# A change to a kernel

A Trainium2 kernel in raw Bass for eight cores. Each change is traced through the code before it is run; then its result is given, and at the end why.

## The inputs

The reference program's inputs, by name, type and shape, before any split over the cores:

~~~text
L0_attn_u: float32 [8, 1024, 512]
L0_attn_in_w: float32 [512, 1536]
L0_attn_in_b: float32 [1536]
L0_attn_short_w: float32 [1536, 3]
L0_attn_short_b: float32 [1536]
L0_attn_mlp_w1: float32 [3, 64]
L0_attn_mlp_b1: float32 [64]
L0_attn_mlp_w2: float32 [64, 64]
L0_attn_mlp_b2: float32 [64]
L0_attn_mlp_w3: float32 [64, 64]
L0_attn_mlp_b3: float32 [64]
L0_attn_mlp_wo: float32 [64, 512]
L0_attn_freq: float32 [1, 64]
L0_attn_filt_bias: float32 [512]
L0_attn_out_w: float32 [512, 512]
L0_attn_out_b: float32 [512]
L0_ffn_router_w: float32 [16, 512]
L0_ffn_router_b: float32 [16]
L0_ffn_w1: float32 [2048, 512]
L0_ffn_b1: float32 [2048]
L0_ffn_w2: float32 [512, 2048]
L0_ffn_b2: float32 [512]
~~~

## The kernel

This version passes the check below. Parts that the changes do not touch are left out, as marked.

~~~python
from contextlib import ExitStack
import numpy as np
import concourse.bass as bass
from concourse import mybir
F32 = mybir.dt.float32
F16 = mybir.dt.float16
ALU = mybir.AluOpType
ACT = mybir.ActivationFunctionType
AX_X = mybir.AxisListType.X
P = 128
NCORES, L, D = 8, 1024, 512
NI, FILT = 3 * D, 64
KD = D // P
NG = D // P
NJ = NI // P
NT = L // P
HF = 512
NCH, NTT = L // HF, HF // P
HID, NE, TOPK = 2048, 16, 4
EPS = 1e-5
NHALF, W = 2, D // 2
GH = NG // NHALF
# ... lines 23 to 28 stand in the diff
SW, SK, SV, SY = 64.0, 64.0, 64.0, 64.0
ORDER = (8, 4, 9, 5, 10, 6, 11, 7, 0, 1, 2, 3)
def build(nc, a, out):
    ctx = ExitStack()
    with ctx:
        def sb(name, offset, shape, dt):
            return nc.alloc_sbuf_tensor_at(name, shape, dt, offset=offset)
        def sem(name):
            return ctx.enter_context(nc.semaphore(name))
        def wait(eng, s, n):
            if n > 0:
                eng.wait_ge(s, n)
        K = 1024
        XS = 384
        XT = XS + 16 * K
        INW = XT + 16 * K
        R56 = INW + 24 * K
        FM = R56 + 24 * K + 64
        IM = FM + 12800
        KH = IM + 12800
        X0 = KH + 34 * K
        KS = X0 + 16 * K
        VX = KS + 16 * K
        Z32 = VX + 16 * K
        ZHL = Z32 + 16 * K
        END = ZHL + 16 * K
        assert END <= 224 * K
        x_sb = sb("x_sb", XS, [P, NT, D], F32)
        xt_hi, xt_lo = (sb(n, XT + 8 * K * i, [P, KD, L], F16) for i, n in enumerate(("xt_hi", "xt_lo")))
        inw_hi, inw_lo = (sb(n, INW + 12 * K * i, [P, KD, NI], F16) for i, n in enumerate(("inw_hi", "inw_lo")))
# ... lines 59 to 66 stand in the diff
        x0 = sb("x0", X0, [P, NG, L], F32)
        ks = sb("ks", KS, [P, NHALF, NT, W], F32)
        xs = sb("xs", KS, [P, NHALF, NT, W], F32)
        xn = [sb(f"xn{i}", VX + 2 * K * i, [P, D], F32) for i in range(4)]
        vx = sb("vx", VX, [P, NG, L], F32)
        f_a, f_n, f_r, f_h = (sb(n, Z32 + 2 * K * i, [P, HF], F32) for i, n in enumerate(("f_a", "f_n", "f_r", "f_h")))
        zt_w1 = sb("zt_w1", ZHL, [3, L + FILT], F32)
        zt, fw1 = zt_w1[:, 0:L], zt_w1[:, L:L + FILT]
# ... lines 75 to 91 stand in the diff
        yconv = sb("yconv", R56 + 8 * K, [P, NT, GH, P], F32)
        g_at = (FM, XT)
        g_hi = [sb(f"g_hi{h}", g_at[h], [P, GH, L], F16) for h in range(NHALF)]
        g_lo = [sb(f"g_lo{h}", g_at[h] + 4 * K, [P, GH, L], F16) for h in range(NHALF)]
        wst = [sb(f"wst{i}", at, [P, 1024], F32) for i, at in enumerate(
            (XT + 8 * K, XT + 12 * K, FM + 8 * K, IM + 4 * K, KH + 8 * K, KH + 12 * K))]
        w1_hi, w1_lo = (sb(n, INW + 16 * K * i, [P, KD, HID], F16) for i, n in enumerate(("w1_hi", "w1_lo")))
        ow_hi, ow_lo = (sb(n, R56 + 16 * K + 4 * K * i, [P, KD, D], F16) for i, n in enumerate(("ow_hi", "ow_lo")))
        w2_hi, w2_lo = (sb(n, KH + 16 * K * i, [P, NE, D], F16) for i, n in enumerate(("w2_hi", "w2_lo")))
        xres = sb("xres", ZHL, [P, NT, D], F32)
        ht_hi = [sb(f"ht_hi{m}", X0 + 8 * K * m, [P, KD, HF], F16) for m in range(NCH)]
        ht_lo = [sb(f"ht_lo{m}", X0 + 8 * K * m + 4 * K, [P, KD, HF], F16) for m in range(NCH)]
        NHB = 4
        hid_hi = [sb(f"hid_hi{i}", KS + 2 * K * i, [P, HF], F16) for i in range(NHB)]
        hid_lo = [sb(f"hid_lo{i}", KS + 2 * K * i + K, [P, HF], F16) for i in range(NHB)]
        xn2 = [sb(f"xn2_{i}", KS + 8 * K + 2 * K * i, [P, D], F32) for i in range(2)]
# ... lines 108 to 133 left out
        ps = ctx.enter_context(nc.psum_tensor("ps", [P, 8 * HF], F32))
# ... lines 135 to 138 left out
        x_in = [sem(f"x_in{t}") for t in range(NT)]
        const_in, filt_in, decay_in, fwd_in, inv_in = (sem(n) for n in ("const_in", "filt_in", "decay_in", "fwd_in",
                                                                      "inv_in"))
        inw_in = [sem(f"inw_in{k}") for k in range(KD)]
        eps_d, pad0, tabs = sem("eps_d"), sem("pad0"), sem("tabs")
        st_d, ag_d, sd_d, rs_d, nm_d, xn_d, go = (sem(n) for n in ("st_d", "ag_d", "sd_d", "rs_d", "nm_d", "xn_d", "go"))
        xt_t, xt_h, xt_l = sem("xt_t"), sem("xt_h"), sem("xt_l")
        sw_set = sem("sw_set")
        inw_s, inw_h, inw_l = sem("inw_s"), sem("inw_h"), sem("inw_l")
        f_mm, f_dve, f_sin, k_mm, k_tap, k_fb = (sem(n) for n in ("f_mm", "f_dve", "f_sin", "k_mm", "k_tap", "k_fb"))
# ... lines 149 to 157 stand in the diff
        w_h, w_l = sem("w_h"), sem("w_l")
        b1_in, b1_s, sm_in, rw_h, rw_l, w_s = (sem(n) for n in ("b1_in", "b1_s", "sm_in", "rw_h", "rw_l", "w_s"))
        xr_in = [sem(f"xr_in{t}") for t in range(NT)]
        ob_in, xr_b, xr_b2 = sem("ob_in"), sem("xr_b"), sem("xr_b2")
        op_mm, x1_d, st2, ag2, sd2, rs2, xn_2 = (sem(n) for n in ("op_mm", "x1_d", "st2", "ag2", "sd2", "rs2", "xn_2"))
        ht_t, ht_h, ht_l = sem("ht_t"), sem("ht_h"), sem("ht_l")
        ro_mm, ro_ev, tk, pk_d = (sem(n) for n in ("ro_mm", "ro_ev", "tk", "pk_d"))
        f1, f2, h_r, h_h, h_l, o_d, o_st = (sem(n) for n in ("f1", "f2", "h_r", "h_h", "h_l", "o_d", "o_st"))
        ND, NP_ = 13, 8
        NDI, NPI = 21, 9
        ODD_SUMS = (0, 2, 4, 6, 8, 12)
        X_BANK = (0, 1, 2, 3, 0, 1, 7, 6)
# ... lines 170 to 197 left out
        def wait_piece_room(eng, i):
# ... lines 199 to 203 left out
            if i == OW_N + 1:
                eng.wait_ge(pt_d, NHALF * NPAIR)
# ... lines 206 to 210 left out
        B_RO, B_XT, B_HID, B_ACC = (7, 2), 2, (0, 1, 3), 4
        OP_BANK, FIRST_XT = (0, 1, 6, 7, 4, 5, 2, 3), (0, 1, 6, 7)
        def tile_at(what, e):
            t, rest = divmod(e - PLAN[what], 2)
# ... lines 215 to 217 left out
        def _(sp):
            for t in range(NT):
                sp.dma_start(x_sb[:, t, :], a["x"][t * P:(t + 1) * P, :]).then_inc(x_in[t], 16)
# ... lines 221 to 228 stand in the diff
                if i == OW_N:
                    sp.wait_ge(up_mm, NJ)
                if i == OW_N + 2:
                    sp.wait_ge(fw_mm, 4 * NPAIR)
                if i == OW_N + 3:
                    sp.wait_ge(iv_mm, 2 * NG)
                if i >= OW_N + NST:
# ... lines 236 to 243 stand in the diff
            for t in range(NT):
                sp.dma_start(xres[:, t, :], a["x"][t * P:(t + 1) * P, :]).then_inc(xr_in[t], 16)
            for dst, name in ((out_b, "out_b"), (b2, "b2")):
                sp.dma_start(dst[:, :], a[name].partition_broadcast(P)).then_inc(ob_in, 16)
            load_piece(OW_N + 3)
            sp.wait_ge(ib_d, 2 * NDI)
            sp.wait_ge(ib_p, 2 * NPI)
            sp.dma_start(rw_f[:, :, :], a["rwt"].rearrange("(k p) n -> p k n", p=P)).then_inc(sm_in, 16)
            sp.dma_start(rb[:, :], a["rb"].partition_broadcast(P)).then_inc(sm_in, 16)
            sp.dma_start(restart[:, :], a["restart"].partition_broadcast(P)).then_inc(sm_in, 16)
            for i in range(OW_N + NST, NW):
                load_piece(i)
            for n in range(NT):
                m, t = divmod(n, NTT)
                sp.wait_ge(o_d, (m * NE + NE - 1) * NTT + t + 1)
                sp.dma_start(out[n * P:(n + 1) * P, :], xres[:, n, :]).then_inc(o_st, 16)
            sp.wait_ge(o_st, 16 * NT)
        @block.tensor
        def _(pe):
            mm = nc.tensor.matmul
            def mm3(o, s, m, start, stop):
                mm(o, s[0], m[0], start=start, stop=False)
                mm(o, s[0], m[1], start=False, stop=False)
                return mm(o, s[1], m[0], start=False, stop=stop)
            def filter_layer(n):
                if n:
                    pe.wait_ge(f_sin, n)
                for c in range(2):
                    cs = slice(FILT * c, FILT * (c + 1))
                    if n == 0:
                        last = mm(bank(6)[cs, :], fw1[:, :], zt[:, c * HF:(c + 1) * HF], start=True, stop=True)
                    else:
                        last = mm(bank(6)[cs, :], (fw2, fw3)[n - 1][cs, :], f_h[cs, :], start=True, stop=True)
                last.then_inc(f_mm, 1)
            def transpose_x(t):
# ... lines 279 to 284 left out
                for k in range(KD):
                    last = nc.tensor.transpose(bank(X_BANK[t])[:, k * P:(k + 1) * P], xn[t % 4][:, k * P:(k + 1) * P],
                                               ident[:, :])
                last.then_inc(xt_t, 1)
            def project_part(s, k, halves=range(2)):
                j, b = ORDER[s], up_bank(s)
                js = slice(j * P, (j + 1) * P)
                for c in halves:
                    cs = slice(c * HF, (c + 1) * HF)
                    last = mm3(bank(b + c), (inw_hi[:, k, js], inw_lo[:, k, js]), (xt_hi[:, k, cs], xt_lo[:, k, cs]),
                               k == 0, k == KD - 1)
                if k == KD - 1 and 1 in halves:
                    last.then_inc(up_mm, 1)
            def project(s):
                if s == NJ - 1:
                    pe.wait_ge(pt_d, 2 * NPAIR - 1)
                else:
                    wait(pe, up_ev, s - 1)
                for k in range(KD):
                    project_part(s, k)
            def taps(j):
                pe.wait_ge(xt_l, min(j + 5, NT))
                wait(pe, k_tap, j - 3)
                c, q = divmod(j, NT // 2)
                cs = slice(FILT * c, FILT * (c + 1))
                mm(bank(TAP_BANK[j % 4]), f_h[cs, q * P:(q + 1) * P], fwo[cs, :], start=True, stop=True).then_inc(k_mm, 1)
            def transpose_vx(h, r):
                pe.wait_ge(vx_p, GH * (h + 1))
                if h == 0:
                    pe.wait_ge(k_ev, 3 + r)
                else:
                    pe.wait_ge(k_ev, 7 + r)
                for j in range(4):
                    for g in range(GH):
                        at = pair_bank(r) * HF + j * W + g * P
                        last = nc.tensor.transpose(ps[:, at:at + P],
# ... lines 321 to 356 stand in the diff
                b = 2 + 2 * (i % 2)
                cs = slice(gi * P, (gi + 1) * P)
                for k in range(4):
                    pos = 4 * c + k
# ... lines 361 to 369 stand in the diff
            pe.wait_ge(const_in, 16)
            for t in range(4):
                transpose_x(t)
# ... lines 373 to 386 left out
            for s in range(2):
                for k in range(KD):
                    pe.wait_ge(inw_h, k + 1)
                    pe.wait_ge(inw_l, k + 1)
# ... lines 391 to 397 stand in the diff
            for r in range(2):
                transpose_vx(0, r)
            for s in range(5, 8):
                project(s)
            for n in range(NPAIR, 2 * NPAIR):
# ... lines 403 to 408 left out
            for n in range(2 * NPAIR + 2, 3 * NPAIR):
                forward(n)
            project(9)
            for n in range(3 * NPAIR, 3 * NPAIR + 2):
                forward(n)
# ... lines 414 to 420 stand in the diff
            project(NJ - 1)
            for i in range(5, 8):
                inverse(i)
            def out_high(n, g):
                h, gi = divmod(g, GH)
                high = g_hi[h][:, gi, n * P:(n + 1) * P]
                mm(bank(OP_BANK[n]), high, ow_hi[:, g, :], start=g == 0, stop=False)
                mm(bank(OP_BANK[n]), high, ow_lo[:, g, :], start=False, stop=False)
            def out_low(n, g):
                h, gi = divmod(g, GH)
                last = mm(bank(OP_BANK[n]), g_lo[h][:, gi, n * P:(n + 1) * P], ow_hi[:, g, :],
                          start=False, stop=g == NG - 1)
                if g == NG - 1:
                    last.then_inc(op_mm, 1)
            def transpose_h(m, t, b):
                n = m * NTT + t
                pe.wait_ge(xn_2, n + 1)
                if b == B_XT:
                    wait(pe, ht_h, n)
                    wait(pe, ht_l, n)
# ... lines 441 to 443 left out
                for k in range(KD):
                    last = nc.tensor.transpose(bank(b)[:, k * P:(k + 1) * P], xn2[t % 2][:, k * P:(k + 1) * P],
                                               ident[:, :])
                last.then_inc(ht_t, 1)
            def route(m):
                pe.wait_ge(ht_h, (m + 1) * NTT)
                pe.wait_ge(ht_l, (m + 1) * NTT)
                for t in range(NTT):
                    ts = slice(t * P, (t + 1) * P)
                    for k in range(KD):
                        last = mm3(bank(B_RO[m])[:, t * NE:(t + 1) * NE], (ht_hi[m][:, k, ts], ht_lo[m][:, k, ts]),
                                   (rw_hi[:, k, :], rw_lo[:, k, :]), k == 0, k == KD - 1)
                last.then_inc(ro_mm, 1)
            def mlp_in(n, first=0, end=NTT):
                m, e = divmod(n, NE)
                es, ts = slice(e * P, (e + 1) * P), slice(first * P, end * P)
                wait(pe, h_r, n - 2)
# ... lines 461 to 467 left out
                for k in range(KD):
                    last = mm3(bank(B_HID[n % 3])[:, ts], (w1_hi[:, k, es], w1_lo[:, k, es]),
                               (ht_hi[m][:, k, ts], ht_lo[m][:, k, ts]), k == 0, k == KD - 1)
                if end == NTT:
                    last.then_inc(f1, 1)
# ... lines 473 to 536 left out
        def _(act):
            fn = nc.scalar.activation
# ... lines 539 to 542 left out
            def norm_x(t):
                act.wait_ge(nm_d, t // 4 + 1)
                wait(act, xt_t, t - 3)
# ... lines 546 to 551 left out
            def sine(n):
                act.wait_ge(f_dve, 6 * n + 6)
                fn(f_h[:, :], f_r[:, :], ACT.Sin).then_inc(f_sin, 1)
            def split_inw(k):
                act.wait_ge(inw_s, k + 1)
                fn(inw_hi[:, k, :], inw_f[:, k, :], ACT.Copy).then_inc(inw_h, 1)
            def evacuate(s):
                j = ORDER[s]
                src = bank(up_bank(s), 2)
                act.wait_ge(up_mm, s + 1)
                if s < NJ - 1:
                    if s >= 4:
                        act.wait_ge(cv_2, s - 3 if s < 6 else s - 1)
                    fn(up_of(s)[:, :], src, ACT.Identity, bias=in_b[:, j:j + 1], scale=1.0 / SW)
                else:
                    act.wait_ge(up_mm, NJ)
                    for k in range(2):
                        fn(up_last[k][:, :], src, ACT.Identity, bias=tap_bias[k][:, j:j + 1],
                           scale=tap_scale[k][:, j:j + 1])
                g = j % NG
                if j < NG:
                    act.wait_ge(k_tap, NT)
                    if g == NG // 2:
                        act.wait_ge(py_d, 2)
                    acc = x0[:, g, :]
                else:
                    wait(act, vx_p, g - 1)
                    acc = (acc_x1, acc_v)[j // NG - 1][g % 2][:, :]
                fn(acc, src, ACT.Identity, bias=t1_bias[:, j:j + 1], scale=t1_scale[:, j:j + 1]).then_inc(up_ev, 1)
            def take_vx(h, r):
                act.wait_ge(vx_t, 2 * h + r + 1)
                act.wait_ge(bf_d, ND * (h + 1))
# ... lines 584 to 618 stand in the diff
                h, gi = divmod(g, GH)
                act.wait_ge(g_d, g + 1)
                act.wait_ge(fw_mm, 4 * NPAIR)
                if h:
                    act.wait_ge(cv_2, NJ)
                fn(g_hi[h][:, gi, :].rearrange("p (j q) -> p j q", j=NT), yconv[:, :, gi, :], ACT.Copy).then_inc(g_h, 1)
            def split_w(i):
                wait_piece_room(act, i)
                at, turn = place(i)
                act.wait_ge(w_in[at], 16 * turn)
                fn(staged(i), staged(i), ACT.Copy, scale=SW).then_inc(w_s, 1)
                act.wait_ge(w_s, i + 1)
                fn(piece_parts(i)[0], staged(i), ACT.Copy).then_inc(w_h, 1)
# ... lines 632 to 654 left out
            for k in range(2, KD):
                split_inw(k)
            act.wait_ge(tabs, 8)
# ... lines 658 to 703 stand in the diff
            for i in range(5, 7):
                take_iv(i)
            split_g(0)
            take_iv(7)
# ... lines 708 to 716 left out
            def hidden(n):
                act.wait_ge(f1, n + 1)
                wait(act, h_l, n - 1)
                fn(relu[n % 2][:, :], bank(B_HID[n % 3]), ACT.Relu, bias=b1[:, n % NE:n % NE + 1]).then_inc(h_r, 1)
                act.wait_ge(h_r, n + 1)
                wait(act, f2, (n - NHB + 1) * NTT)
                fn(hid_hi[n % NHB][:, :], relu[n % 2][:, :], ACT.Copy).then_inc(h_h, 1)
            act.wait_ge(sm_in, 16 * 3)
            fn(rw_hi[:, :, :], rw_f[:, :, :], ACT.Copy, scale=SW).then_inc(rw_h, 1)
# ... lines 726 to 750 left out
        def _(dve):
            v = nc.vector
            tt, stt = v.tensor_tensor, v.scalar_tensor_tensor
# ... lines 754 to 785 left out
            def filter_layer(n):
# ... lines 787 to 791 left out
                v.tensor_scalar(f_n[:, :], f_n[:, :], ROUND, None, ALU.subtract).then_inc(f_dve, 1)
                dve.wait_ge(f_dve, 6 * n + 3)
                wait(dve, f_sin, n)
                stt(f_r[:, :], f_n[:, :], -TWO_PI_HI, f_a[:, :], ALU.mult, ALU.add).then_inc(f_dve, 1)
                dve.wait_ge(f_dve, 6 * n + 4)
                stt(f_r[:, :], f_n[:, :], -TWO_PI_LO, f_r[:, :], ALU.mult, ALU.add).then_inc(f_dve, 1)
# ... lines 798 to 804 left out
            def short_conv(s):
                j = ORDER[s]
                g = j % NG
                acc = x0[:, g, :] if j < NG else (acc_x1, acc_v)[j // NG - 1][g % 2][:, :]
                dve.wait_ge(up_ev, s + 1)
                stt(acc[:, 1:], up_of(s)[:, 0:L - 1], short_w[:, 3 * j + 1:3 * j + 2], acc[:, 1:], ALU.mult, ALU.add) \
                    .then_inc(cv_1, 1)
                dve.wait_ge(cv_1, s + 1)
                stt(acc[:, 2:], up_of(s)[:, 0:L - 2], short_w[:, 3 * j:3 * j + 1], acc[:, 2:], ALU.mult, ALU.add) \
                    .then_inc(cv_2, 1)
            def take_taps(j):
                dve.wait_ge(k_mm, j + 1)
                tt(ks[:, :, j, :], bank(TAP_BANK[j % 4]).rearrange("p (h c) -> p h c", h=NHALF),
                   decay[:, j, :].rearrange("p (h c) -> p h c", h=NHALF), ALU.mult).then_inc(k_tap, 1)
            def butterfly(tr, between=None):
                at = ND * tr
# ... lines 821 to 824 left out
                odd = t_m[:, 0:6, :].rearrange("p (r s) w -> p s r w", r=2)[:, 1:3, :, :]
                ends = t_m[:, 6:10, :].rearrange("p (r s) w -> p s r w", r=2)
                at_2, at_6 = FREQ.index(2), FREQ.index(6)
                f73 = slice(FREQ.index(7), FREQ.index(1), -2)
                def done(inst):
                    inst.then_inc(bf_d, 1)
                if tr == 0:
                    dve.wait_ge(k_fb, 2)
                elif tr >= 2:
                    dve.wait_ge(xs_ev, 2 * (tr - 1))
                done(tt(m13, x[:, 1:4, :], x[:, 7:4:-1, :], ALU.subtract))
                done(tt(n13, x[:, 1:4, :], x[:, 7:4:-1, :], ALU.add))
                dve.wait_ge(bf_d, at + 2)
                done(stt(plus, m2n2, C2, x[:, 0:5:4, :], ALU.mult, ALU.add))
                done(stt(minus, m2n2, -C2, x[:, 0:5:4, :], ALU.mult, ALU.add))
                dve.wait_ge(bf_d, at + 4)
                done(stt(m2n2, m3n1, TAN, m1n3, ALU.mult, ALU.add))
# ... lines 842 to 874 stand in the diff
                dve.wait_ge(fw_mm, n + 1)
                if i == 0:
                    dve.wait_ge(k_ev, 2 * NPAIR)
                    dve.wait_ge(kn_d, 4)
                    dve.wait_ge(vx_t, 2)
                if i == 3:
                    dve.wait_ge(vx_t, 4)
                wait(dve, py_d, i - 1)
                for k in range(2):
                    spec = spec_k[:, 2 * p:2 * p + 2, k:k + 1, hs].to_broadcast([P, 2, 2, W])
                    last = tt(prod(i)[k][:, :, :, :], x, spec, ALU.mult)
                    last.then_inc(pt_1, 1)
                dve.wait_ge(pt_1, 2 * i + 2)
                if p == 0:
                    last = tt(prod(i)[0][0:1, 0, 1, :], x[0:1, 0, 1, :], nyq_k[0:1, hs], ALU.mult)
# ... lines 890 to 900 stand in the diff
            filter_layer(0)
            stats_x(1)
            filter_layer(1)
# ... lines 904 to 910 left out
            for j in range(NT):
# ... lines 912 to 928 left out
                if j == 5:
                    dve.wait_ge(tabs, 4)
                    taps_w = short_w.rearrange("p (j k) -> p k j", k=3)
                    for k, shift in enumerate((1, 0)):
                        v.tensor_scalar(tap_scale[k][:, :], taps_w[:, shift, :], 1.0 / SW, None, ALU.mult).then_inc(tabs, 1)
                        tt(tap_bias[k][:, :], in_b, taps_w[:, shift, :], ALU.mult).then_inc(tabs, 1)
# ... lines 935 to 945 stand in the diff
            nyquist(0)
# ... lines 947 to 973 stand in the diff
                dve.wait_ge(cv_2, NJ - NG + g + 1)
                y = yconv[:, :, gi, :]
                stt(y, y, SY / L, x0[:, g, :].rearrange("p (j q) -> p j q", j=NT), ALU.mult, ALU.mult).then_inc(g_d, 1)
            def split_g(g):
                h, gi = divmod(g, GH)
                dve.wait_ge(g_h, g + 1)
                g_parts = [v[h][:, gi, :].rearrange("p (j q) -> p j q", j=NT) for v in (g_lo, g_hi)]
                tt(g_parts[0], yconv[:, :, gi, :], g_parts[1], ALU.subtract) \
                    .then_inc(g_l, 1)
            def inverse_butterfly(h):
                at, base = NDI * h, NPI * h
# ... lines 985 to 993 left out
                def done(inst):
                    inst.then_inc(ib_d, 1)
                C_, D_, PV, UQ, W1_, W3_, E0 = 0, 1, 2, 4, 6, 7, 8
                S17, D17, S35, D35, A, B = ODD_SUMS
                d17s35, d35s17 = slice(D17, S35 + 2, 3), slice(D35, S17, -5)
                dve.wait_ge(iv_ev, 4 * (h + 1))
                if h == 0:
# ... lines 1001 to 1009 stand in the diff
                dve.wait_ge(ib_d, at + 4)
                done(tt(e(slice(E0, E0 + 4, 3)), e(slice(C_, C_ + 2)), x[:, FREQ.index(4), :, :], ALU.add))
                done(tt(e(slice(E0 + 1, E0 + 3)), e(slice(C_, C_ + 2)), x[:, FREQ.index(4), :, :], ALU.subtract))
                done(tt(e(W1_), e(UQ), e(PV + 1), ALU.subtract))
                done(tt(e(W3_), e(UQ), e(PV + 1), ALU.add))
                dve.wait_ge(ib_p, base + 4)
                done(stt(o(slice(A + 1, B + 1, 3)), o(d35s17), TAN, o(d17s35), ALU.mult, ALU.add))
                done(stt(o(slice(A + 3, B + 3, 3)), o(d17s35), -TAN, o(d35s17), ALU.mult, ALU.add))
                dve.wait_ge(ib_d, at + 8)
                wait(dve, g_l, GH * h)
                wait(dve, g_h, GH * h)
# ... lines 1021 to 1024 left out
                dve.wait_ge(ib_d, at + 10)
                dve.wait_ge(ib_p, base + NPI - 1)
                done(tt(o(slice(3, 6)), o(slice(A + 1, A + 4)), o(slice(B, B + 3)), ALU.add))
                dve.wait_ge(ib_d, at + 15)
# ... lines 1029 to 1042 left out
            def residual(m, t, b):
# ... lines 1044 to 1047 left out
                stt(x1, bank(b), 1.0 / (SY * SW), x1, ALU.mult, ALU.add).then_inc(x1_d, 1)
# ... lines 1049 to 1051 left out
            def norm_h(m, t):
                n = m * NTT + t
                wait(dve, ht_t, n - 1)
                v.tensor_scalar(xn2[t % 2][:, :], xres[:, n, :], mv2[:, 2 * n:2 * n + 1], rs2_t[:, n:n + 1],
                                ALU.subtract, ALU.mult).then_inc(xn_2, 1)
# ... lines 1057 to 1061 left out
            def top4(m):
                def by_tile(x):
                    return x[:, :].rearrange("p (t e) -> p t e", t=NTT)
                at = 6 * m
# ... lines 1066 to 1069 left out
                for t in range(NTT):
                    last = v.max(top8[:, 8 * t:8 * t + 8], lg[:, t * NE:(t + 1) * NE])
# ... lines 1072 to 1154 left out
        def _(pool):
            g_ = nc.gpsimd
            tt, stt = g_.tensor_tensor, g_.scalar_tensor_tensor
            def product(g):
# ... lines 1159 to 1161 left out
                tt(vx[:, g, :], acc_v[g % 2][:, :], acc_x1[g % 2][:, :], ALU.mult).then_inc(vx_p, 1)
            def butterfly(tr):
                at = NP_ * tr
                x = (ks, ks, xs, xs)[tr][:, tr % 2, :, :]
                A, B = t_ab[:, 0:4, :], t_ab[:, 4:8, :]
                def done(inst):
                    inst.then_inc(bf_p, 1)
                if tr == 0:
# ... lines 1170 to 1172 left out
                elif tr >= 2:
                    pool.wait_ge(xs_ev, 2 * (tr - 1))
                wait(pool, bf_d, ND * tr)
# ... lines 1176 to 1187 stand in the diff
                acc = x0[:, NG - 1, :]
                pool.wait_ge(up_ev, NJ)
# ... lines 1190 to 1208 stand in the diff
                S17, D17, S35, D35, A, B = ODD_SUMS
                def o(n):
                    return o_t[:, n, :]
                def done(inst):
                    inst.then_inc(ib_p, 1)
                pool.wait_ge(iv_ev, 4 * (h + 1))
                if h:
                    pool.wait_ge(ib_d, NDI * h)
                f1_, f3_, f5_, f7_ = (x[:, FREQ.index(f), :, :] for f in (1, 3, 5, 7))
                done(tt(o_t[:, S17:S17 + 2, :], f1_, f7_, ALU.add))
                done(tt(o_t[:, D17:D17 + 2, :], f1_, f7_, ALU.subtract))
                done(tt(o_t[:, S35:S35 + 2, :], f3_, f5_, ALU.add))
                done(tt(o_t[:, D35:D35 + 2, :], f3_, f5_, ALU.subtract))
                pool.wait_ge(ib_p, at + 4)
                done(tt(o(A), o(S17), o(S35), ALU.add))
                done(tt(o(A + 2), o(S17), o(S35), ALU.subtract))
                done(tt(o(B + 1), o(D17 + 1), o(D35 + 1), ALU.add))
                done(tt(o(B + 3), o(D17 + 1), o(D35 + 1), ALU.subtract))
                pool.wait_ge(ib_p, at + NPI - 1)
                pool.wait_ge(ib_d, NDI * h + 10)
                done(tt(o(slice(0, 3)), o(slice(A + 1, A + 4)), o(slice(B, B + 3)), ALU.subtract))
            def split_w(i):
                pool.wait_ge(w_h, i + 1)
                hi, lo = piece_parts(i)
                tt(lo, staged(i), hi, ALU.subtract).then_inc(w_l, 1)
# ... lines 1234 to 1238 left out
            def split_inw(k):
                pool.wait_ge(inw_h, k + 1)
                tt(inw_lo[:, k, :], inw_f[:, k, :], inw_hi[:, k, :], ALU.subtract).then_inc(inw_l, 1)
            for k in range(KD - 1):
                scale_inw(k)
            for k in range(2):
                split_inw(k)
            scale_inw(KD - 1)
# ... lines 1247 to 1265 stand in the diff
            last_conv()
            odd_inverse(1)
            for i in range(1, OW_N):
# ... lines 1269 to 1294 left out
def layouts(x):
# ... lines 1296 to 1300 left out
    return {
# ... lines 1302 to 1311 left out
        "rb": np.concatenate([x["L0_ffn_router_b"]] * NTT),
        "w1t": x["L0_ffn_w1"].T,
        "b1": cols(x["L0_ffn_b1"], NE),
# ... lines 1315 to 1323 stand in the diff
    p = np.arange(P // 2)
    a0 = 2 * np.pi * np.outer(q, 16 * p) / 2048
    a8 = 2 * np.pi * np.outer(q, 8 + 16 * p) / 2048
    none = np.zeros((P, P // 2))
    s0 = -np.sin(a0)
    s0[:, 0] = np.cos(np.pi * q)
    fwd += [np.hstack([np.cos(a0), none]), np.hstack([none, np.cos(a8)]), np.hstack([s0, none]),
            np.hstack([none, -np.sin(a8)])]
    c0, n0 = np.cos(a0).T.copy(), -np.sin(a0).T
    c0[0] *= 0.5
    n0[0] = 0.5 * np.cos(np.pi * q)
    none = none.T
    inv += [np.vstack([c0, none]), np.vstack([none, np.cos(a8).T]), np.vstack([n0, none]), np.vstack([none, -np.sin(a8).T])]
    for f in FREQ[1:]:
        ang = 2 * np.pi * np.outer(q, f + 16 * np.arange(P)) / 2048
        c, s = np.cos(ang), np.sin(ang)
        fwd += [c, -s, -c]
        inv += [-s.T, c.T, s.T]
    return [np.stack(m, axis=1) for m in (fwd, inv)]
def position_features():
    f = np.float32
    t = np.linspace(0.0, 1.0, L, dtype=f)
    w = (f(2.0 * np.pi) * np.linspace(0.0, L - 1.0, L, dtype=f) / f(L)).astype(f)
    angle = f(0.0001) * w
    return np.stack([t, np.cos(angle), -np.sin(angle)]).astype(f)
def constants():
    f = np.float32
# ... lines 1351 to 1361 stand in the diff
    nc = bass.Bass("TRN2", target_bir_lowering=False, dynamic_dma_scratch_size=256)
    given = {k: np.asarray(v) for k, v in inputs.items()}
    x = given["L0_attn_u"]
# ... lines 1365 to 1372 left out
~~~

## The check

Each version is built for the chip and then run in the instruction-level simulator with its race detector on. The run must end, and the outputs must be finite and agree with the reference within bounds. A version can fail by a data race, a semaphore race, a deadlock, NaN or inf, wrong values, a read of memory that it has not written, or a refusal by the build. The simulator fills memory that was never written with NaN and refuses most reads of bytes that still belong to an earlier tile.

## Change 1, to the kernel above

~~~diff
--- before.py
+++ after.py
@@ -23,6 +23,7 @@
 NPOS = 8
 NPAIR = NPOS // 2
 FREQ = (0, 2, 4, 6, 1, 3, 5, 7)
+PAIRS = (2, 3, 0, 1)
 NMAT = 4 + 3 * (NPOS - 1)
 C1, C2, C3 = (float(np.cos(np.pi * k / 8)) for k in (1, 2, 3))
 TAN = C3 / C1
@@ -59,8 +60,8 @@
         inw_f = sb("inw_f", R56, [P, KD, NI], F32)
         acc_v = [sb(f"acc_v{i}", R56 + 4 * K * i, [P, L], F32) for i in range(2)]
         acc_x1 = [sb(f"acc_x1{i}", R56 + 8 * K + 4 * K * i, [P, L], F32) for i in range(2)]
-        fwd_hi, fwd_lo = (sb(n, FM + 6400 * i, [P, NMAT, P], F16) for i, n in enumerate(("fwd_hi", "fwd_lo")))
-        inv_hi, inv_lo = (sb(n, IM + 6400 * i, [P, NMAT, P], F16) for i, n in enumerate(("inv_hi", "inv_lo")))
+        fwd = sb("fwd", FM, [P, NMAT, P], F32)
+        inv = sb("inv", IM, [P, NMAT, P], F32)
         spec_k = sb("spec_k", KH, [P, NPOS, 2, D], F32)
         nyq_k = sb("nyq_k", KH + 32 * K, [P, D], F32)
         decay = sb("decay", X0, [P, NT, D], F32)
@@ -75,17 +76,13 @@
         fw = sb("fw", ZHL + 5 * K, [P, 2 * FILT + D], F32)
         fw2, fw3, fwo = fw[:, 0:FILT], fw[:, FILT:2 * FILT], fw[:, 2 * FILT:2 * FILT + D]
         filtb = sb("filtb", ZHL + 8 * K, [1, D], F32)
-        z32 = sb("z32", Z32, [P, NPOS, 2, W], F32)
-        z_hi, z_lo = (sb(n, ZHL + 8 * K * i, [P, NPOS, 2, W], F16) for i, n in enumerate(("z_hi", "z_lo")))
+        z = [sb(f"z{i}", (Z32, ZHL)[i], [P, NPOS, 2, W], F32) for i in range(2)]
         t_ab = sb("t_ab", XS, [P, 8, W], F32)
         t_c = sb("t_c", XS + 8 * K, [P, 2, W], F32)
         t_m = sb("t_m", IM, [P, 10, W], F32)
         prod_even, prod_odd, prod_1 = ([sb(f"{n}_{k}", at + 4 * K * k, [P, 2, 2, W], F32) for k in range(2)]
                                        for n, at in (("prod_even", VX), ("prod_odd", VX + 8 * K), ("prod_1", X0 + 8 * K)))
-        y32 = [sb(f"y32_{i}", KS + 4 * K * i, [P, 2, 2, W], F32) for i in range(2)]
-        y_at = (R56, ZHL)
-        yh = [sb(f"yh{h}", y_at[h], [P, NPOS, 2, W], F16) for h in range(NHALF)]
-        yl = [sb(f"yl{h}", y_at[h] + 8 * K, [P, NPOS, 2, W], F16) for h in range(NHALF)]
+        y = [sb(f"y{h}", (R56, ZHL)[h], [P, NPOS, 2, W], F32) for h in range(NHALF)]
         iv = [sb(f"iv{h}", (Z32, KS)[h], [P, NPOS, 2, GH, P], F32) for h in range(NHALF)]
         e_t = sb("e_t", XS, [P, 12, W], F32)
         o_t = sb("o_t", VX, [P, 16, W], F32)
@@ -149,9 +146,8 @@
         up_mm, up_ev, cv_1, cv_2, vx_p, vx_t, xs_ev = (sem(n) for n in ("up_mm", "up_ev", "cv_1", "cv_2", "vx_p", "vx_t",
                                                                       "xs_ev"))
         bf_d, bf_p = sem("bf_d"), sem("bf_p")
-        z_he, z_ho, z_le, z_lo_ = (sem(n) for n in ("z_he", "z_ho", "z_le", "z_lo_"))
         fw_mm, k_ev, kn_d = sem("fw_mm"), sem("k_ev"), sem("kn_d")
-        pt_1, pt_d, py_d, y_h, y_l = (sem(n) for n in ("pt_1", "pt_d", "py_d", "y_h", "y_l"))
+        pt_1, pt_d, py_d = (sem(n) for n in ("pt_1", "pt_d", "py_d"))
         iv_mm, iv_ev, ib_d, ib_p = (sem(n) for n in ("iv_mm", "iv_ev", "ib_d", "ib_p"))
         g_d, g_h, g_l = sem("g_d"), sem("g_h"), sem("g_l")
         w_in = [sem(f"w_in{i}") for i in range(NST + OW_N)]
@@ -221,8 +217,7 @@
             for k in range(KD):
                 sp.dma_start(inw_f[:, k, :], a["in_w"][k * P:(k + 1) * P, :]).then_inc(inw_in[k], 16)
             sp.dma_start(decay[:, :, :], a["decay"].rearrange("(j p) c -> p j c", p=P)).then_inc(decay_in, 16)
-            sp.dma_start(fwd_hi[:, :, :], a["fwd_hi"]).then_inc(fwd_in, 16)
-            sp.dma_start(fwd_lo[:, :, :], a["fwd_lo"]).then_inc(fwd_in, 16)
+            sp.dma_start(fwd[:, :, :], a["fwd"]).then_inc(fwd_in, 16)
             def load_piece(i):
                 if i == 0:
                     sp.wait_ge(pt_d, NPAIR + 2)
@@ -236,8 +231,7 @@
                     sp.wait_ge(w_l, i - NST + 1)
                 sp.dma_start(staged(i), piece_source(i)).then_inc(w_in[place(i)[0]], 16)
             sp.wait_ge(bf_d, 4 * ND)
-            sp.dma_start(inv_hi[:, :, :], a["inv_hi"]).then_inc(inv_in, 16)
-            sp.dma_start(inv_lo[:, :, :], a["inv_lo"]).then_inc(inv_in, 16)
+            sp.dma_start(inv[:, :, :], a["inv"]).then_inc(inv_in, 16)
             for i in range(OW_N + 3):
                 load_piece(i)
             sp.wait_ge(iv_mm, 2 * NG)
@@ -321,36 +315,35 @@
                                                    vx[:, GH * h + g, (4 * r + j) * P:(4 * r + j + 1) * P], ident[:, :])
                 last.then_inc(vx_t, 1)
             def forward(n):
-                tr, p = divmod(n, NPAIR)
+                tr, at_pair = divmod(n, NPAIR)
+                p = PAIRS[at_pair]
                 if n == 0:
                     pe.wait_ge(k_tap, NT)
                 if n < 2 * NPAIR + 2:
                     wait(pe, k_ev, n - 1)
                 else:
                     pe.wait_ge(pt_d, n - 2 * NPAIR - 1)
-                if tr == 1 and p < 2:
-                    pe.wait_ge(xs_ev, 1 + p)
-                if tr == 2 and p < 2:
-                    pe.wait_ge(xs_ev, 3 + p)
+                if tr == 1 and at_pair < 2:
+                    pe.wait_ge(xs_ev, 1 + at_pair)
+                if tr == 2 and at_pair < 2:
+                    pe.wait_ge(xs_ev, 3 + at_pair)
                 if p < 2:
-                    pe.wait_ge(z_he, tr + 1)
-                    pe.wait_ge(z_le, tr + 1)
+                    pe.wait_ge(bf_d, ND * (tr + 1))
+                    pe.wait_ge(bf_p, NP_ * (tr + 1))
                 else:
-                    pe.wait_ge(z_ho, tr + 1)
-                    pe.wait_ge(z_lo_, tr + 1)
+                    pe.wait_ge(bf_d, ND * (tr + 1) - 3)
                 for i in range(2):
                     pos = 2 * p + i
                     for ri in range(2):
                         o = bank(pair_bank(n) + i)[:, ri * W:(ri + 1) * W]
                         for src in range(2):
                             at = ((0, 1), (2, 3))[ri][src] if pos == 0 else 1 + 3 * pos + ((0, 1), (1, 2))[ri][src]
-                            last = mm3(o, (fwd_hi[:, at, :], fwd_lo[:, at, :]),
-                                       (z_hi[:, pos, src, :], z_lo[:, pos, src, :]), src == 0, src == 1)
+                            last = mm(o, fwd[:, at, :], z[tr % 2][:, pos, src, :], start=src == 0, stop=src == 1)
                 last.then_inc(fw_mm, 1)
             def inverse(i):
-                h, c, gi = i // 4, i // 2 % 2, i % 2
-                pe.wait_ge(y_l, NPAIR * h + 2 * c + 2)
-                pe.wait_ge(y_h, NPAIR * h + 2 * c + 2)
+                h, turn, gi = i // 4, i // 2 % 2, i % 2
+                c = PAIRS[2 * turn] // 2
+                pe.wait_ge(py_d, NPAIR * h + 2 * turn + 2)
                 wait(pe, iv_ev, i - 1)
                 if i == 0:
                     pe.wait_ge(up_ev, NJ - 1)
@@ -361,9 +354,8 @@
                     o = ps[:, b * HF + k * 2 * P:b * HF + (k + 1) * 2 * P]
                     for src in range(2):
                         at = 2 * src if pos == 0 else 1 + 3 * pos + 1 - src
-                        last = mm3(o, (yh[h][:, pos, src, cs], yl[h][:, pos, src, cs]),
-                                   [v[:, at:at + 2, :].rearrange("p a n -> p (a n)") for v in (inv_hi, inv_lo)],
-                                   src == 0, src == 1)
+                        last = mm(o, y[h][:, pos, src, cs], inv[:, at:at + 2, :].rearrange("p a n -> p (a n)"),
+                                  start=src == 0, stop=src == 1)
                 last.then_inc(iv_mm, 1)
             pe.wait_ge(filt_in, 16 * 3)
             filter_layer(0)
@@ -391,7 +383,7 @@
                     project_part(s, k, range(1, 2) if k < 2 else range(2))
             for s in range(2, 4):
                 project(s)
-            pe.wait_ge(fwd_in, 32)
+            pe.wait_ge(fwd_in, 16)
             for n in range(NPAIR):
                 forward(n)
             project(4)
@@ -414,7 +406,7 @@
             project(10)
             for n in range(3 * NPAIR + 2, 4 * NPAIR):
                 forward(n)
-            pe.wait_ge(inv_in, 32)
+            pe.wait_ge(inv_in, 16)
             inverse(0)
             for i in range(1, 5):
                 inverse(i)
@@ -584,35 +576,17 @@
                 act.wait_ge(bf_p, NP_ * (h + 1))
                 fn(xs[:, h, 4 * r:4 * r + 4, :], bank(pair_bank(r), 2).rearrange("p (j c) -> p j c", j=4), ACT.Copy) \
                     .then_inc(xs_ev, 1)
-            def split_z(tr, odd):
-                act.wait_ge(bf_d, ND * tr + (ND - 3 if odd else ND))
-                wait(act, fw_mm, NPAIR * (tr - 1) + 2 + 2 * odd if tr else 0)
-                ps_ = slice(4 * odd, 4 * odd + 4)
-                fn(z_hi[:, ps_, :, :], z32[:, ps_, :, :], ACT.Copy).then_inc((z_he, z_ho)[odd], 1)
             def take_k(n):
-                h, p = divmod(n, NPAIR)
+                h, p = n // NPAIR, PAIRS[n % NPAIR]
                 act.wait_ge(fw_mm, n + 1)
-                if n == NPAIR - 1:
+                if n == PAIRS.index(NPAIR - 1):
                     act.wait_ge(cv_2, 4)
                 fn(spec_k[:, 2 * p:2 * p + 2, :, h * W:(h + 1) * W],
                    bank(pair_bank(n), 2).rearrange("p (i k c) -> p i k c", i=2, k=2), ACT.Copy, scale=1.0 / (SK * SV)) \
                     .then_inc(k_ev, 1)
-            def split_y(i):
-                h, p = divmod(i, NPAIR)
-                act.wait_ge(py_d, i + 1)
-                if i == 0:
-                    act.wait_ge(vx_p, NG)
-                if h:
-                    act.wait_ge(fw_mm, 3 * NPAIR + p + 1)
-                fn(yh[h][:, 2 * p:2 * p + 2, :, :], y32[i % 2][:, :, :, :], ACT.Copy).then_inc(y_h, 1)
             def take_iv(i):
-                h, c, gi = i // 4, i // 2 % 2, i % 2
+                h, c, gi = i // 4, PAIRS[2 * (i // 2 % 2)] // 2, i % 2
                 act.wait_ge(iv_mm, i + 1)
-                if h == 0:
-                    act.wait_ge(z_le, 4)
-                    act.wait_ge(z_lo_, 4)
-                else:
-                    act.wait_ge(y_l, 2 * NPAIR)
                 fn(iv[h][:, 4 * c:4 * c + 4, :, gi, :], bank(2 + 2 * (i % 2), 2).rearrange("p (f k q) -> p f k q", f=4, k=2),
                    ACT.Copy).then_inc(iv_ev, 1)
             def split_g(g):
@@ -658,46 +632,24 @@
             act.wait_ge(inw_l, KD)
             for s in range(2):
                 evacuate(s)
-            split_z(0, 1)
-            split_z(0, 0)
             for s in range(2, 4):
                 evacuate(s)
             for n in range(NPAIR):
                 take_k(n)
-            split_z(1, 0)
-            split_z(1, 1)
             for r in range(2):
                 take_vx(0, r)
             for s in range(4, 6):
                 evacuate(s)
             for s in range(6, 8):
                 evacuate(s)
-            take_k(NPAIR)
-            take_k(NPAIR + 1)
-            split_z(2, 0)
-            take_k(NPAIR + 2)
-            take_k(NPAIR + 3)
-            split_z(2, 1)
+            for n in range(NPAIR, 2 * NPAIR):
+                take_k(n)
             for r in range(2):
                 take_vx(1, r)
-            evacuate(8)
-            split_y(0)
-            split_z(3, 0)
-            split_y(1)
-            split_z(3, 1)
-            evacuate(9)
-            split_y(2)
-            split_y(3)
-            evacuate(10)
-            split_y(4)
-            take_iv(0)
-            split_y(5)
-            take_iv(1)
-            split_y(6)
-            take_iv(2)
-            take_iv(3)
-            split_y(7)
-            take_iv(4)
+            for s in range(8, 11):
+                evacuate(s)
+            for i in range(5):
+                take_iv(i)
             for i in range(OW_N):
                 split_w(i)
             evacuate(11)
@@ -842,33 +794,27 @@
                 dve.wait_ge(bf_d, at + 5)
                 done(stt(m3n3, m1n3, -TAN, m3n1, ALU.mult, ALU.add))
                 dve.wait_ge(bf_d, at + 6)
-                wait(dve, z_lo_, tr)
+                wait(dve, fw_mm, NPAIR * (tr - 1) if tr > 1 else 0)
+                zt_ = z[tr % 2]
                 for i, f in enumerate((1, 5)):
-                    done(stt(z32[:, FREQ.index(f), :, :], odd[:, i, :, :], C1, ends[:, i, :, :], ALU.mult, ALU.add))
-                done(stt(z32[:, f73, 0, :], odd[:, :, 0, :], -C1, ends[:, :, 0, :], ALU.mult, ALU.add))
-                done(stt(z32[:, f73, 1, :], odd[:, :, 1, :], C1, ends[:, :, 1, :], ALU.mult, ALU.subtract))
+                    done(stt(zt_[:, FREQ.index(f), :, :], odd[:, i, :, :], C1, ends[:, i, :, :], ALU.mult, ALU.add))
+                done(stt(zt_[:, f73, 0, :], odd[:, :, 0, :], -C1, ends[:, :, 0, :], ALU.mult, ALU.add))
+                done(stt(zt_[:, f73, 1, :], odd[:, :, 1, :], C1, ends[:, :, 1, :], ALU.mult, ALU.subtract))
                 if between is not None:
                     between()
                 dve.wait_ge(bf_p, NP_ * (tr + 1))
-                wait(dve, z_le, tr)
                 A, B = t_ab[:, 0:4, :], t_ab[:, 4:8, :]
-                done(stt(z32[:, at_2, :, :], A[:, 0:2, :], C2, B[:, 0:3:2, :], ALU.mult, ALU.add))
-                done(stt(z32[:, at_6, 0, :], A[:, 0, :], -C2, B[:, 0, :], ALU.mult, ALU.add))
-                done(stt(z32[:, at_6, 1, :], A[:, 1, :], C2, B[:, 2, :], ALU.mult, ALU.subtract))
-            def split_z(tr, odd):
-                dve.wait_ge((z_he, z_ho)[odd], tr + 1)
-                wait(dve, fw_mm, NPAIR * (tr - 1) + 2 + 2 * odd if tr else 0)
-                ps_ = slice(4 * odd, 4 * odd + 4)
-                tt(z_lo[:, ps_, :, :], z32[:, ps_, :, :], z_hi[:, ps_, :, :], ALU.subtract) \
-                    .then_inc((z_le, z_lo_)[odd], 1)
+                done(stt(zt_[:, at_2, :, :], A[:, 0:2, :], C2, B[:, 0:3:2, :], ALU.mult, ALU.add))
+                done(stt(zt_[:, at_6, 0, :], A[:, 0, :], -C2, B[:, 0, :], ALU.mult, ALU.add))
+                done(stt(zt_[:, at_6, 1, :], A[:, 1, :], C2, B[:, 2, :], ALU.mult, ALU.subtract))
             def nyquist(h):
                 hs = slice(h * W, (h + 1) * W)
-                dve.wait_ge(k_ev, NPAIR * h + 1)
+                dve.wait_ge(k_ev, NPAIR * h + PAIRS.index(0) + 1)
                 v.tensor_copy(nyq_k[0:1, hs], spec_k[0:1, 0, 1, hs]).then_inc(kn_d, 1)
                 dve.wait_ge(kn_d, 2 * h + 1)
                 v.memset(spec_k[0:1, 0, 1, hs], 0.0).then_inc(kn_d, 1)
             def multiply(i):
-                h, p = divmod(i, NPAIR)
+                h, p = i // NPAIR, PAIRS[i % NPAIR]
                 n = 2 * NPAIR + i
                 x = bank(pair_bank(n), 2).rearrange("p (i k c) -> p i k c", i=2, k=2)
                 hs = slice(h * W, (h + 1) * W)
@@ -890,11 +836,6 @@
                     last.then_inc(pt_d, 1)
                 else:
                     dve.sem_inc(pt_d, 1)
-            def split_y(i):
-                h, p = divmod(i, NPAIR)
-                dve.wait_ge(y_h, i + 1)
-                ps_ = slice(2 * p, 2 * p + 2)
-                tt(yl[h][:, ps_, :, :], y32[i % 2][:, :, :, :], yh[h][:, ps_, :, :], ALU.subtract).then_inc(y_l, 1)
             dve.wait_ge(const_in, 16)
             stats_x(0)
             root_x(0)
@@ -935,11 +876,9 @@
             dve.wait_ge(k_tap, NT)
             butterfly(0, between=lambda: short_conv(0))
             short_conv(1)
-            split_z(0, 0)
             short_conv(2)
             short_conv(3)
             butterfly(1)
-            split_z(1, 0)
             short_conv(4)
             dve.wait_ge(b1_in, 16)
             v.tensor_scalar(b1[:, :], b1[:, :], SW, None, ALU.mult).then_inc(b1_s, 1)
@@ -947,27 +886,12 @@
             butterfly(2, between=lambda: short_conv(5))
             short_conv(6)
             short_conv(7)
-            split_z(2, 0)
             nyquist(1)
-            split_z(2, 1)
             butterfly(3, between=lambda: (multiply(0), multiply(1)))
-            multiply(2)
-            split_y(0)
-            split_z(3, 0)
-            multiply(3)
-            split_y(1)
-            short_conv(8)
-            multiply(4)
-            split_y(2)
-            multiply(5)
-            split_y(3)
-            short_conv(9)
-            multiply(6)
-            split_y(4)
-            multiply(7)
-            split_y(5)
-            short_conv(10)
-            split_y(6)
+            for i in range(2, 2 * NPAIR):
+                multiply(i)
+                if i in (3, 5, 7):
+                    short_conv(8 + (i - 3) // 2)
             def gate(g):
                 h, gi = divmod(g, GH)
                 dve.wait_ge(ib_d, NDI * (h + 1))
@@ -1001,9 +925,7 @@
                     dve.wait_ge(bf_p, 4 * NP_)
                 done(tt(e(C_), z(0, 0), z(0, 1), ALU.add))
                 done(tt(e(D_), z(0, 0), z(0, 1), ALU.subtract))
-                if h == 0:
-                    split_y(2 * NPAIR - 1)
-                else:
+                if h:
                     split_g(GH * h - 1)
                 done(tt(e(slice(PV, PV + 2)), x[:, FREQ.index(2), :, :], x[:, FREQ.index(6), :, :], ALU.add))
                 done(tt(e(slice(UQ, UQ + 2)), x[:, FREQ.index(2), :, :], x[:, FREQ.index(6), :, :], ALU.subtract))
@@ -1176,12 +1098,13 @@
                 done(tt(A, x[:, 0:4, :], x[:, 4:8, :], ALU.add))
                 done(tt(B, x[:, 0:4, :], x[:, 4:8, :], ALU.subtract))
                 pool.wait_ge(bf_p, at + 1)
-                wait(pool, z_le, tr)
+                wait(pool, fw_mm, NPAIR * (tr - 1) if tr > 1 else 0)
+                zt_ = z[tr % 2]
                 done(tt(t_c[:, :, :], A[:, 0:2, :], A[:, 2:4, :], ALU.add))
-                done(tt(z32[:, FREQ.index(4), :, :], A[:, 0:2, :], A[:, 2:4, :], ALU.subtract))
+                done(tt(zt_[:, FREQ.index(4), :, :], A[:, 0:2, :], A[:, 2:4, :], ALU.subtract))
                 pool.wait_ge(bf_p, at + 4)
-                done(tt(z32[:, 0, 0, :], t_c[:, 0, :], t_c[:, 1, :], ALU.add))
-                done(tt(z32[:, 0, 1, :], t_c[:, 0, :], t_c[:, 1, :], ALU.subtract))
+                done(tt(zt_[:, 0, 0, :], t_c[:, 0, :], t_c[:, 1, :], ALU.add))
+                done(tt(zt_[:, 0, 1, :], t_c[:, 0, :], t_c[:, 1, :], ALU.subtract))
                 done(tt(A[:, 0, :], B[:, 1, :], B[:, 3, :], ALU.subtract))
                 done(tt(A[:, 1, :], B[:, 1, :], B[:, 3, :], ALU.add))
             def last_conv():
@@ -1190,19 +1113,15 @@
                 tt(acc[:, 1:], acc[:, 1:], up_last[0][:, 0:L - 1], ALU.add).then_inc(cv_1, 1)
                 pool.wait_ge(cv_1, NJ)
                 tt(acc[:, 2:], acc[:, 2:], up_last[1][:, 0:L - 2], ALU.add).then_inc(cv_2, 1)
-            def split_z(tr):
-                pool.wait_ge(z_ho, tr + 1)
-                wait(pool, fw_mm, NPAIR * tr if tr else 0)
-                tt(z_lo[:, 4:8, :, :], z32[:, 4:8, :, :], z_hi[:, 4:8, :, :], ALU.subtract).then_inc(z_lo_, 1)
             def combine(i):
                 kr, ki = prod(i)
+                h, p = i // NPAIR, PAIRS[i % NPAIR]
                 pool.wait_ge(pt_d, i + 1)
                 if i == 0:
-                    pool.wait_ge(bf_d, 3 * ND)
-                wait(pool, y_l, i - 1)
-                y = y32[i % 2]
-                tt(y[:, :, 0, :], kr[:, :, 0, :], ki[:, :, 1, :], ALU.subtract)
-                tt(y[:, :, 1, :], kr[:, :, 1, :], ki[:, :, 0, :], ALU.add).then_inc(py_d, 1)
+                    pool.wait_ge(vx_p, NG)
+                to = y[h][:, 2 * p:2 * p + 2, :, :]
+                tt(to[:, :, 0, :], kr[:, :, 0, :], ki[:, :, 1, :], ALU.subtract)
+                tt(to[:, :, 1, :], kr[:, :, 1, :], ki[:, :, 0, :], ALU.add).then_inc(py_d, 1)
             def odd_inverse(h):
                 at = NPI * h
                 x = iv[h][:, :, :, :, :].rearrange("p f k g q -> p f k (g q)")
@@ -1247,19 +1166,14 @@
             for k in range(2, KD):
                 split_inw(k)
             butterfly(0)
-            split_z(0)
             product(0)
             butterfly(1)
             product(1)
-            split_z(1)
             butterfly(2)
             product(2)
             product(3)
             butterfly(3)
-            combine(0)
-            combine(1)
-            split_z(3)
-            for i in range(2, 2 * NPAIR):
+            for i in range(2 * NPAIR):
                 combine(i)
             odd_inverse(0)
             split_w(0)
@@ -1315,9 +1229,6 @@
         "w2t": x["L0_ffn_w2"].T,
         "b2": x["L0_ffn_b2"],
     }
-def parts(m):
-    hi = m.astype(np.float16)
-    return hi, (m - hi.astype(np.float64)).astype(np.float16)
 def transform_matrices():
     q = np.arange(P)
     fwd, inv = [], []
@@ -1351,11 +1262,11 @@
     t = np.linspace(0.0, 1.0, L, dtype=f)
     deltas = np.linspace(np.log(0.01) / 1.5, np.log(0.01) / 0.3, D, dtype=f)
     decay = np.exp(-t[:, None] * np.abs(deltas)[None, :])
-    fwd, inv = (parts(m) for m in transform_matrices())
+    fwd, inv = (m.astype(f) for m in transform_matrices())
     return {
         "decay": (decay * f(SK)).astype(f),
         "restart": np.tile((np.arange(NE) > 0).astype(f), NTT),
-        "fwd_hi": fwd[0], "fwd_lo": fwd[1], "inv_hi": inv[0], "inv_lo": inv[1],
+        "fwd": fwd, "inv": inv,
     }
 def kernel(**inputs):
     from concourse.bass_utils import run_bass_kernel_spmd
~~~

### Trace

1. Hunks in order.
- Constants: `PAIRS = (2, 3, 0, 1)`.
- Buffers: `fwd` at FM and `inv` at IM become fp32. `z` becomes two 16 KiB buffers at Z32 and ZHL. `y` has one fp32 buffer per half, at R56 and ZHL; `y32` goes.
- Semaphores: `z_he, z_ho, z_le, z_lo_, y_h, y_l` go.
- SP: one DMA each for `fwd` and `inv`. `load_piece` keeps its waits.
- PE: `forward` and `inverse` walk pairs in PAIRS order with plain fp32 matmuls; `fwd_in` and `inv_in` waits drop to 16.
- ACT: `split_z` and `split_y` go; `take_k` and `take_iv` are re-indexed.
- DVE: `butterfly` writes `z[tr % 2]`; `nyquist` and `multiply` are re-indexed; splits go.
- Pool: `butterfly` writes `z[tr % 2]`; `combine` writes `y` directly.
- Host: fp32 matrices replace the parts.

2. Sizes. NMAT = 4 + 3*7 = 25, so 25*128*4 = 12800 bytes, the same as the two 6400-byte halves, ending at IM and KH exactly. `z[i]` is 8*2*256*4 = 16384 bytes, ending at ZHL and END. No growth.

3. Operands. `mm(o, fwd[:, at, :], z[tr % 2][:, pos, src, :], ...)` is fp32 with a [128,128] stationary operand and 256 moving columns; `inverse` also moves 256. Two groups share a bank, but each finishes (src 0, then 1) before the next one starts, so clearing bits on start does no harm: the Trainium skill says the danger is two groups open at once. Legal.

4. Counts. DVE `butterfly` increments `bf_d` by 2+2+1+1+2+2+3 = 13 = ND; the odd outputs are numbers 7 to 10, so `ND * (tr + 1) - 3` covers them. `f73` is slice(7, 4, -2), positions 7 and 5; f = 1 and 5 give positions 4 and 6. Pool makes 2+2+2+2 = 8 = NP_. Pairs 2 and 3 need only the odd positions; pairs 0 and 1 wait for both totals.

5. Is `z` overwritten while PE reads it? For tr = 2 both writers wait `fw_mm` >= 4, for tr = 3 >= 8. Each says that the transform two back, on the same buffer, has finished. z[1] at ZHL covers the old filter inputs; tr = 1 is behind DVE's `dve.wait_ge(k_tap, NT)` and `k_fb` waits, and Pool waits `bf_d` >= 13. Closed.

6. Does `y[1]` at ZHL destroy z[1]? `combine(4)` has p = 2 and writes positions 4:6, the very bytes that `forward(12)` read. It waits `pt_d` >= 5, hence `multiply(4)`, hence `fw_mm` >= 13. `combine(7)` writes positions 2:4 behind `fw_mm` >= 16. Closed. `y[0]` at R56 overlays `acc_v` and `acc_x1`; `pool.wait_ge(vx_p, NG)` covers their last readers.

7. Inverse order. i = 0: turn 0, c = 1, positions 4..7, `py_d` >= 2, which are the combines of pairs 2 and 3. i = 2: c = 0, `py_d` >= 4. i = 6: `py_d` >= 8. `take_iv` uses the same c. iv[0] on Z32 follows `iv_mm`, and PE runs the inverses after forward(15); the Trainium skill says matmuls complete in program order. Closed.

8. `take_k`: pair 3 is now n = 1, and the `cv_2` >= 4 wait moved with it. DVE reaches `short_conv(3)` without needing `forward`, since `evacuate(2)` and `evacuate(3)` precede `take_k` on ACT. No cycle. `nyquist(0)` waits `k_ev` >= 3 and `nyquist(1)` >= 7, the takes of pair 0. Both hold.

9. Late ordering. `multiply(2)` needs `py_d` >= 1 and `fw_mm` >= 11; Pool's `butterfly(3)` needs only `bf_d` 39, `xs_ev` 4 and `fw_mm` 8, so `combine(0)` is reached. short_conv calls are 8, 9, 10 after i = 3, 5, 7. `evacuate(10)` needs `cv_2` >= 9 and `py_d` >= 2, both available. No deadlock in the printed lines.

10. Who else depended on the old pair order? The diff leaves `sp.wait_ge(pt_d, NPAIR + 2)` in `load_piece(0)`: `pt_d` >= 6, which means multiplies 0 to 5. Which bytes does piece 0 fill? `place` and `staged` are left out, but the stages can be matched to the waits. `wst` has six 4 KiB slots: XT+8K, XT+12K, FM+8K, IM+4K, KH+8K, KH+12K. Piece OW_N waits `up_mm` NJ (the XT readers), OW_N+2 waits `fw_mm` 16 (FM), OW_N+3 waits `iv_mm` 8 (IM). Those are slots 0 to 3. `w_in` has NST + OW_N entries, and reuse begins at OW_N + NST. So NST = 4, OW_N = 2, and the first pieces take the two left over: KH+8K and KH+12K.

11. What lives there? `spec_k` starts at KH; a position is 2*512*4 = 4 KiB and a pair 8 KiB. KH+8K to KH+16K is positions 2 and 3, pair 1. In the old order `multiply(5)` was h = 1, p = 1, the last reader of pair 1, so `pt_d` >= 6 was exactly its release. That agreement confirms the slot matching.

12. New order: i = 4, 5, 6, 7 give p = 2, 3, 0, 1. `pt_d` = 6 now says that pairs 2 and 3 of half 1 are done. Pair 1 of half 1 is read by `multiply(7)`: `spec_k[:, 2 * p:2 * p + 2, k:k + 1, hs]` with positions 2:4 and columns 256:512, at KH+8K to KH+16K.

13. Could another wait hold the DMA back? SP first waits `bf_d` >= 52. DVE reaches 52 at the end of `butterfly(3)`, before `multiply(2)`, so this gives nothing. Then `inv` is issued and `load_piece(0)` waits for 6 only. The DMA writes pieces of `ow` at KH+8K and KH+12K while `multiply(6)` and `multiply(7)` are still to come; `multiply(7)` waits `fw_mm` >= 16, `pt_1`/`py_d` counts, and nothing from `w_in`. Neither direction is ordered: a write by DMA against a read by VectorE on the same bytes.

14. Is the reading on the other side ordered? `split_w(0)` scales the staged piece in place after `w_in`, and ACT issues it after `take_iv(4)`, with `py_d` >= 6 behind it; that also does not reach `multiply(7)` by itself, and what `wait_piece_room` asks for piece 0 is left out.

15. Weighing. The fp32 substitution, double buffering, counts and semaphore removals close. The reorder moved pair 1 from multiply 5 to multiply 7 while SP's release of its bytes stayed at `pt_d` >= 6. The missing order holds on every schedule, and the race detector should report it before any output is compared; spoiled products would be the consequence. The one inference is the slot of pieces 0 and 1, which the waits and slot list fix tightly. The forecast is a data race on `spec_k` against the staging DMA.

Verdict before the run: it fails with a data race (chance of passing: 5 in 100).

### Result

The version read memory that it had not written, or went out of bounds.

~~~text
RuntimeError: Attempt to read data for sbuf tensor spec_k_55 (id: 18) accessed memory that's potentially conflicting with
  - wst4_99 (line 36, 
~~~

## Trying a fix

Steps 10 to 13 found this. The message, cut after `wst4`, names `spec_k` against the staging tile at KH+8K. `load_piece(0)` releases it at `pt_d` 6, but `PAIRS` moved its last reader to `multiply(7)`. The wait must cover all eight multiplies; piece 1 follows behind it.

~~~diff
--- before.py
+++ after.py
@@ -221,5 +221,5 @@
             def load_piece(i):
                 if i == 0:
-                    sp.wait_ge(pt_d, NPAIR + 2)
+                    sp.wait_ge(pt_d, 2 * NPAIR)
                 if i == OW_N:
                     sp.wait_ge(up_mm, NJ)
~~~

`pt_d` reaches 8 only after `multiply(7)` has waited for its products, so both staging DMAs, and ACT's in-place scaling behind `w_in`, follow every read of `spec_k`. The new risk is a cycle, but `multiply(7)` needs only `fw_mm` 16 and `py_d` 6, and neither depends on a staged piece: ACT calls `split_w` after `take_iv(4)`. What remains is a second fault in left-out lines or in the reordered transforms. Chance of passing: 88 in 100.

The patched version failed with a data race.

~~~text
RaceCondition: Single-core race (core 0)
WRITE(o_t_89) without proper synchronization with prior op READ(prod_even_0_78) which is Pool instruction #62, but this WRITE is only synchronized with Pool instructions through #61.
Prior Instruction I-3832 :  PL TensorTensor out=[dt.float32@y1_85_set:[[4096, 128], [512, 2], [1, 256]]] in=[dt.float32@prod_even_0_78_set:[[1024, 128], [512, 2], [1, 256]], dt.float32@prod_even_1_79_set+256:[[1024, 128], [512, 2], [1, 256]]] op=AluOpType.subtract 
Current Instruction I-3838 :  PL TensorTensor out=[dt.float32@o_t_89_set:[[4096, 128], [1, 512]]] in=[dt.float32@iv0_86_set+2048:[[4096, 128], [1, 512]], dt.float32@iv0_86_set+3584:[[4096, 128], [1, 512]]] op=AluOpType.add  update:S[ib_p]++1
~~~

### A second try, on top of the first

The first fault is gone; one that it hid now shows. In `odd_inverse(0)` Pool's first sum writes S17 and its neighbour, the start of `o_t` at VX, over `prod_even`. The prior read writes `y1` at offset 0, positions 0 and 1, so it is `combine(6)` with p = 0. Pool waits only `iv_ev` 4, and the four inverses behind it need `py_d` 4. With `split_y` and its `y_l` counts, change 1 removed the chain that told Pool its own late combines had completed. `o_t` spans 16 KiB, so A and B also meet `prod_odd` at VX+8K, read by `combine(7)`. A repair must supply `py_d` 8 before the first write; DVE's `o_t` writes follow through `ib_p`.

~~~diff
--- before.py
+++ after.py
@@ -1132,4 +1132,5 @@
                     inst.then_inc(ib_p, 1)
                 pool.wait_ge(iv_ev, 4 * (h + 1))
+                pool.wait_ge(py_d, 2 * NPAIR)
                 if h:
                     pool.wait_ge(ib_d, NDI * h)
~~~

`py_d` reaches 8 when `combine(7)` completes, and Pool issues all eight combines before `odd_inverse(0)`, so the wait cannot form a cycle and both product buffers are free by then. In half 1 it already holds. DVE's writes to `o_t` come after `ib_p` 4, hence after it too. The remaining risk is another order that the removed `z_` and `y_` semaphores carried, in left-out lines or PSUM banks; the printed overlays close. Chance of passing: 80 in 100.

The patched version passed the check.

The run confirms both waits together; the patched version was not run on a chip. They cure the faults, but `py_d` 8 is one count more than needed: the first four sums fill slots 0 to 7, 8 KiB over `prod_even`, and `combine(7)` is already ordered before A and B by "pool.wait_ge(ib_p, at + 4)". So 7 would do, not run. The body of `prod` is left out: that `combine(7)` reads `prod_odd` is inferred from the buffer names and from "wait(dve, py_d, i - 1)", which lets `multiply(7)` write while `combine(6)` may still read. Given up: overlap of the staging loads with multiplies 6 and 7.

## Why change 1 failed

The rule for the first fault is printed with the check: most reads of bytes that now belong to another tensor are refused. Before the change half 1 read pair 1 in `multiply(5)`, inside the count of `sp.wait_ge(pt_d, NPAIR + 2)`.

For the second fault the rule is that Pool compute may rewrite bytes only after a wait or an explicit drain that implies completion of their last read, on the same queue too. Before the change ACT issued `split_y(6)`, which waited `py_d` 7, before `take_iv(3)`, so `iv_ev` 4 carried `combine(6)`. The `y_l` counts did not: `combine(7)` waited only `y_l` 6, which reaches back to `combine(5)`.

A chip would be harmed by the first fault too (not run): nothing orders that DMA against `multiply(7)`, so weights could be multiplied as spectrum. For the second the harm is doubtful. The Trainium skill's GPSIMD Engine Reference says that each core starts an instruction once it has finished its own share of the one before, and the reported read and write both cover all 128 partitions. A chip would probably keep that pair in order even without the wait, which the detector asks for.

The trace in hindsight. Steps 10 to 13 reached the real cause of the first failure, but step 15 chose the wrong class. It assumed the race detector would speak first, although the check printed beforehand also refuses "most reads of bytes that still belong to an earlier tile".

Step 15 is also false in saying that "semaphore removals close". Steps 6 and 7 checked `y` and Z32 but not `o_t` over the products. The second run showed that gap as a data race once the staging load was held back. The patched version waits for `py_d` and passes.

To carry over. When a change permutes the order in which parts of a buffer are consumed, redo every counted wait that releases its bytes to an overlay. When it deletes instructions from a queue, check which later waits relied on what those instructions had waited for.
